# A change to a kernel

A Trainium2 kernel in raw Bass. Each change is traced through the code before it is run; then its result is given, and at the end why.

## The inputs

From the reference program:

~~~python
kernel_name = 'mk_flamingo_gated_d4_seqx_r8_4cd68b'
~~~

The reference program's inputs, by name, type and shape:

~~~text
x: float32 [16, 128, 128]
ctx_1024: float32 [16, 128, 128]
mask_1x1xSxS2_ik0: int32 [1, 1, 128, 128]
g_xattn: float32 [4]
g_ffn: float32 [4]
L0_ffn_Wr: float32 [128, 8]
L0_ffn_Wg: float32 [8, 128, 256]
L0_ffn_Wu: float32 [8, 128, 256]
L0_ffn_Wd: float32 [8, 256, 128]
L1_xattn_hW: float32 [128, 128]
L1_xattn_hb: float32 [128]
L1_xattn_cW: float32 [128, 128]
L1_xattn_cb: float32 [128]
L1_xattn_qW: float32 [128, 128]
L1_xattn_qb: float32 [128]
L1_xattn_kW: float32 [128, 128]
L1_xattn_kb: float32 [128]
L1_xattn_vW: float32 [128, 128]
L1_xattn_vb: float32 [128]
L1_xattn_oW: float32 [128, 128]
L1_xattn_ob: float32 [128]
L1_ffn_router_w: float32 [16, 128]
L1_ffn_bias: float32 [16]
L1_ffn_gate_w: float32 [16, 128, 128]
L1_ffn_up_w: float32 [16, 128, 128]
L1_ffn_down_w: float32 [16, 128, 128]
L1_ffn_sh_gate_w: float32 [128, 256]
L1_ffn_sh_up_w: float32 [128, 256]
L1_ffn_sh_down_w: float32 [256, 128]
L2_xattn_Wq: float32 [128, 128]
L2_xattn_bq: float32 [128]
L2_xattn_Wk: float32 [128, 128]
L2_xattn_bk: float32 [128]
L2_xattn_Wv: float32 [128, 128]
L2_xattn_bv: float32 [128]
L2_xattn_Wo: float32 [128, 128]
L2_xattn_bo: float32 [128]
L2_ffn_slot_init: float32 [64, 128]
L2_ffn_slot_scale: float32 [64, 1]
L2_ffn_w1: float32 [64, 256]
L2_ffn_b1: float32 [64]
L2_ffn_w2: float32 [64, 64]
L2_ffn_b2: float32 [64]
L2_ffn_gru_wih: float32 [384, 128]
L2_ffn_gru_whh: float32 [384, 128]
L2_ffn_gru_bih: float32 [384]
L2_ffn_gru_bhh: float32 [384]
L2_ffn_wv: float32 [128, 128]
L2_ffn_bv: float32 [128]
L2_ffn_wo: float32 [128, 128]
L2_ffn_bo: float32 [128]
L2_ffn_tau: float32 [1]
L3_xattn_w_q: float32 [128, 128]
L3_xattn_b_q: float32 [128]
L3_xattn_w_k: float32 [128, 128]
L3_xattn_b_k: float32 [128]
L3_xattn_w_v: float32 [128, 128]
L3_xattn_b_v: float32 [128]
L3_xattn_w_o: float32 [128, 128]
L3_xattn_b_o: float32 [128]
L3_ffn_gate_w: float32 [32, 128]
L3_ffn_gate_bias: float32 [32]
L3_ffn_w_gate: float32 [32, 64, 128]
L3_ffn_w_up: float32 [32, 64, 128]
L3_ffn_w_down: float32 [32, 128, 64]
L3_ffn_sh_gate: float32 [128, 128]
L3_ffn_sh_up: float32 [128, 128]
L3_ffn_sh_down: float32 [128, 128]
~~~

## The kernel

This version passes the check below. Parts that the changes do not touch are left out, as marked.

~~~python
from contextlib import ExitStack
import numpy as np
import concourse.bass as bass
from concourse import mybir
F32 = mybir.dt.float32
BF16 = mybir.dt.bfloat16
I32 = mybir.dt.int32
F32R = mybir.dt.float32r
ALU = mybir.AluOpType
ACT = mybir.ActivationFunctionType
AX = mybir.AxisListType
P = 128
# ... lines 13 to 29 left out
MOE = {
    1: dict(E=8, F=256, SH=0, K=2, GK=0),
    3: dict(E=16, F=128, SH=256, K=4, GK=2),
    7: dict(E=32, F=64, SH=128, K=8, GK=4),
# ... lines 34 to 39 left out
LAG = 8
GATES, UPS, ACTIVE, HIDDEN, BROADCAST = 2, 3, 3, LAG + 2, 6
MAIN = (1, 3, 4, 6, 7)
STEP = {p: NG * at for at, p in enumerate(MAIN)}
# ... lines 44 to 46 left out
SMALL = dict(
# ... lines 48 to 60 left out
CONST = dict(ident=(P, P), causal=(P, P), up=(P, 2 * P), rowmask=(P, HEAD_TILES))
def columns(table):
    at, n = {}, 0
    for name, (rows, cols) in table.items():
        at[name] = (rows, n, cols)
        n += cols
    return at, n
SMALL_AT, SMALL_N = columns(SMALL)
CONST_AT, CONST_N = columns(CONST)
FIRST_N = PHASES + MOE[1]["E"]
WIDE_AT = SMALL_AT["Wq4"][1]
class Place:
    def __init__(self):
        self.no, self.n0, self.r0, self.d0, self.k0 = {}, {}, {}, {}, {}
        n = r = d = k = 0
        for at, (p, m) in enumerate(MOE.items()):
            self.no[p], self.n0[p], self.r0[p], self.d0[p], self.k0[p] = NG * at, n, r, d, k
# ... lines 78 to 84 left out
PLACE = Place()
class Steps:
    def __init__(self, eng, sem):
        self.eng, self.sem, self.n = eng, sem, 0
    def add(self, instruction):
        instruction.then_inc(self.sem, 1)
        self.n += 1
        return self.n
    def settle(self, n=None):
        self.eng.wait_ge(self.sem, self.n if n is None else n)
# ... lines 95 to 99 left out
def build(nc, small_d, const_d, constb_d, x_d, ctx_d, mask_d, moe_d, out_d, wrow_d):
    with ExitStack() as ctx:
# ... lines 102 to 108 left out
        def sem(name):
            if name not in sems:
                sems[name] = ctx.enter_context(nc.semaphore(name))
            return sems[name]
# ... lines 113 to 124 left out
        def S(name, a=0, b=None):
            rows, at, cols = SMALL_AT[name]
            return small[0:rows, at + a:at + (cols if b is None else b)]
        def K(name):
            rows, at, cols = CONST_AT[name]
            return const[0:rows, at:at + cols]
# ... lines 131 to 166 left out
        def norm_stats(st, g):
            for j in range(GB):
                st.add(nc.vector.bn_stats(out=stats[:, j, :], in_=token_tile(g, j)))
            st.settle()
            for j in range(GB):
                st.add(nc.vector.bn_aggr(out=mv[:, j, :], in_=stats[:, j, :]))
            st.settle()
            nc.vector.tensor_scalar(var[:], mv[:, :, 1], LN_EPS, None, ALU.add).then_inc(sem("var_ready"), 1)
# ... lines 175 to 180 left out
        def finish_dve(dve, g, s):
            dve.wait_ge(sem("yt_ready"), s)
            nc.vector.tensor_tensor(X[:, bass.ds(g * TG, TG)], X[:, bass.ds(g * TG, TG)], T[:],
                                    ALU.add).then_inc(sem("x_updated"), 1)
            dve.wait_ge(sem("x_updated"), s)
        def finish_pe(pe, s):
            pe.wait_ge(sem("xhat_t_ready"), s + 1)
# ... lines 188 to 191 left out
        def norm_pe(pe, s, h):
            pe.wait_ge(sem("xhat_ready"), s + 1)
            if s > 1:
                pe.wait_ge(sem("x_updated"), s - 1)
# ... lines 196 to 198 left out
        def norm_act(act, s, h):
            act.wait_ge(sem("xt_ready"), s + 1)
            nc.scalar.copy(xhat_t[h][:], T[:]).then_inc(sem("xhat_t_ready"), 1)
        def result_act(act, p, s):
# ... lines 203 to 205 left out
            nc.scalar.activation(ysb[:], Y[:], ACT.Identity, bias=ybias[:, p:p + 1],
                                 scale=tgate[:, p:p + 1]).then_inc(sem("ysb_ready"), 1)
# ... lines 208 to 230 left out
        def p0_pe(pe):
# ... lines 232 to 237 left out
            def result(g):
# ... lines 239 to 249 left out
            result(0)
            result(1)
            norm_pe(pe, 0, 0)
            result(2)
            pe.wait_ge(sem("first_loaded"), 16)
            route_pe(pe, 1)
            result(3)
        def p0_dve(dve, st):
# ... lines 258 to 267 left out
            def apply(g):
                dve.wait_ge(sem("p0_rstd"), g + 1)
                for j in range(GB):
                    ins = v.tensor_scalar(xhat0[g][:, j * P:(j + 1) * P], token_tile(g, j),
                                          mv0[:, g, j, 0:1], rstd0[:, g, j:j + 1], ALU.subtract, ALU.mult)
                ins.then_inc(sem("p0_xhat"), 1)
# ... lines 274 to 279 left out
            def update(g):
                dve.wait_ge(sem("p0_out"), g + 1)
                x = X[:, g * TG:(g + 1) * TG]
                v.scalar_tensor_tensor(x, OUT0[g][:], tgate[:, 0:1], x, ALU.mult, ALU.add)\
                    .then_inc(sem("p0_updated"), 1)
                dve.wait_ge(sem("p0_updated"), g + 1)
# ... lines 286 to 288 left out
            apply(0)
            mask(0)
            apply(1)
# ... lines 292 to 294 left out
            update(0)
            norm_stats(st, 0)
            statistics(3)
            norm_apply(dve, 0, 0, 0)
            apply(2)
            mask(2)
            apply(3)
            mask(3)
            x_low_dve(dve, 1)
            update(1)
            update(2)
            for _ in route_dve(dve, st, 1):
                pass
            update(3)
        def p0_act(act):
# ... lines 310 to 316 left out
            scores_act(act, 1)
            for k in range(2):
                weights_hi(act, 1, 3, k)
        def p0_pool(pool, power):
# ... lines 321 to 329 left out
            power(0)
# ... lines 331 to 353 left out
        def setup_pe(pe, step):
            mm = nc.tensor.matmul
            if step == 0:
                pe.wait_ge(sem("weights_loaded"), 16)
                pe.wait_ge(sem("w_row_ready"), 1)
# ... lines 359 to 368 left out
            else:
                pe.wait_ge(sem("setup_read"), 2)
                pe.wait_ge(sem("logits_read"), PLACE.no[1] + 2)
# ... lines 372 to 378 left out
        def setup_dve(dve, st):
# ... lines 380 to 431 left out
            st.add(v.reciprocal(rtau[:], rtau[:]))
# ... lines 433 to 458 left out
        route = {}
        for p, m in MOE.items():
            E, NGR = m["E"], m["E"] // m["EG"]
            t = dict(
                vals=sb(f"vals{p}", [P, GB, E + 8 - m["K"]]), rep=sb(f"rep{p}", [P, GB, 8]),
                work=sb(f"work{p}", [P, GB, E + 8 - m["K"]]), m8=sb(f"m8_{p}", [P, GB, 8]),
                msk=sb(f"msk{p}", [P, GB, E]), sig=sb(f"sig{p}", [P, GB, E]),
                w=sb(f"w{p}", [P, GB, E]), tot=sb(f"tot{p}", [P, GB]), rec=sb(f"rec{p}", [P, GB]),
                comb=sb(f"comb{p}", [P, GB, E]))
            if not m["GK"]:
                t.update(r1=sb(f"r1_{p}", [P, GB, E]))
            if m["GK"]:
                t.update(
# ... lines 472 to 475 left out
            route[p] = t
# ... lines 477 to 492 left out
        def normed(dve, st, t, E, factor, eps):
# ... lines 494 to 498 left out
            st.add(v.reciprocal(t["rec"][:], t["tot"][:]))
# ... lines 500 to 503 left out
        def logits_of(p):
            return T[:, 0:GB * MOE[p]["E"]].rearrange("p (j e) -> p j e", j=GB)
        def route_top2(dve, st, p, g):
            m, t, v = MOE[p], route[p], nc.vector
            E, k = m["E"], PLACE.no[p] + g
            dve.wait_ge(sem("logits"), k + 1)
            v.tensor_copy(t["vals"][:, :, 0:E], logits_of(p)).then_inc(sem("logits_read"), 1)
            dve.wait_ge(sem("logits_read"), k + 1)
            yield
            yield from top_k(st, t["vals"], t["m8"], t["rep"], t["work"], m["K"])
            v.tensor_tensor(t["r1"][:], t["vals"][:, :, 0:E], t["m8"][:, :, 0:1].to_broadcast([P, GB, E]),
                            ALU.subtract).then_inc(sem("shifted"), 1)
            st.add(v.tensor_scalar(t["msk"][:], t["work"][:, :, 0:E], TAKEN, None, ALU.is_equal))
            st.settle()
            yield
            dve.wait_ge(sem("exp_ready"), k + 1)
            st.add(v.tensor_tensor(t["w"][:], t["sig"][:], t["msk"][:], ALU.mult))
            st.settle()
            yield from normed(dve, st, t, E, 1.0, 0.0)
        def route_groups(dve, st, p, g):
# ... lines 524 to 529 stand in the diff
            at = 0
            for d in (1, 2, 3):
                st.add(v.tensor_tensor(t["pair"][:, :, at:at + 4 - d], t["s"][:, :, 0:4 - d],
                                       t["s"][:, :, d:4], ALU.add))
                at += 4 - d
            st.settle()
            st.add(v.tensor_reduce(t["gv"][:, :, 0:NGR], t["pair"][:].rearrange("p (j n) e -> p j n e", j=GB),
                                   AX.X, ALU.max))
            st.settle()
            yield
# ... lines 540 to 560 left out
            st.add(v.tensor_tensor(t["w"][:], t["sig"][:], t["msk"][:], ALU.mult))
# ... lines 562 to 565 left out
        class Stream:
            def __init__(self, phases, ride):
                self.groups = [(p, g) for p in phases for g in range(NG)]
                self.first, self.chunks, self.at, self.ride = [], [], {}, {}
                for G, (p, g) in enumerate(self.groups):
                    self.first.append(len(self.chunks))
                    self.chunks += [(G, i) for i in range(MOE[p]["NC"])]
                self.n0 = PLACE.n0[phases[0]]
                end = len(self.groups) - 1
                for G, (p, g) in enumerate(self.groups):
                    NC = MOE[p]["NC"]
                    to = self.groups[G + 1][0] if G < end else None
                    if G == end:
                        table = dict(xt=1, query=3, key=6, value=9, result=LAG + 3) if ride else dict(result=LAG + 2)
# ... lines 580 to 586 stand in the diff
                        self.at[what, self.first[G] + i] = G
                    if G < end:
                        self.at["stats", self.first[G] + NC - 7] = G
                if ride:
                    for g in range(NG):
                        u = self.first[g + 1] + LAG + 4
                        for engine, table in RIDE.items():
                            for d, steps in table.items():
                                for what in steps:
# ... lines 596 to 602 left out
        RIDE = dict(
            pe={1: ("k",), 2: ("v",), 4: ("xt",), 5: ("q",), 6: ("score",), 10: ("turn",), 11: ("av",), 12: ("out",)},
            act={1: ("k",), 4: ("xt",), 5: ("q",), 7: ("exp",), 10: ("turn",)},
            dve={0: ("stats",), 2: ("v",), 3: ("apply",), 6: ("max",), 8: ("norm",), 11: ("add_q",), 12: ("update",)},
            pool={1: ("power",), 4: ("bias",)},
        )
        STREAMS = (Stream((1, 3), True), Stream((7,), False))
        def ride_pe(pe, g, what):
# ... lines 611 to 621 left out
            elif what == "xt":
# ... lines 623 to 635 left out
            elif what == "turn":
# ... lines 637 to 650 left out
        def ride_act(act, g, what):
# ... lines 652 to 654 left out
            elif what == "xt":
# ... lines 656 to 660 left out
            elif what == "exp":
                act.wait_ge(sem("ride_nb"), g + 1)
                for j in range(GB):
                    ins = nc.scalar.activation(pr2[:, tiles(j)], R[:, tiles(j)], ACT.Exp, bias=nb2[:, j:j + 1],
                                               scale=SCALE2, accum_out=rs2[:, j:j + 1])
# ... lines 666 to 669 left out
        def ride_dve(dve, st, g, what):
# ... lines 671 to 681 left out
            elif what == "apply":
# ... lines 683 to 695 left out
            elif what == "norm":
                dve.wait_ge(sem("ride_exp"), g + 1)
                st.add(v.reciprocal(ri2[:], rs2[:]))
# ... lines 699 to 710 left out
        def ride_pool(pool, g, what):
            gp = nc.gpsimd
            if what == "power":
# ... lines 714 to 724 left out
        def after_down(eng, p, g, i):
            if i == MOE[p]["NC"] - 1:
                eng.wait_ge(sem("y_ready"), STEP[p] + g + 1)
            else:
                eng.wait_ge(sem("down_mm"), PLACE.d0[p] + g * (MOE[p]["NC"] - 1) + i + 1)
        def route_pe(pe, p):
            pe.wait_ge(sem("xhat_t_ready"), STEP[p] + 1)
            for j in range(GB):
                ins = nc.tensor.matmul(logits_of(p)[:, j, :], xhat_t[0][:, j * P:(j + 1) * P], S(f"Wr{p}"),
                                       start=True, stop=True)
            ins.then_inc(sem("logits"), 1)
        def turn_pe(pe, p):
            pe.wait_ge(sem("comb_ready"), PLACE.no[p] + 1)
            for j in range(GB):
                ins = nc.tensor.transpose(T[0:MOE[p]["E"], j * P:(j + 1) * P], route[p]["comb"][:, j, :], ident)
            ins.then_inc(sem("turned"), 1)
        def x_high_act(act, p):
            act.wait_ge(sem("xhat_t_ready"), STEP[p] + 1)
            nc.scalar.copy(x_hi[0], xhat_t[0][:]).then_inc(sem("x_hi_ready"), 1)
        def scores_act(act, p, g=0):
            if MOE[p]["GK"]:
                act.wait_ge(sem("logits"), PLACE.no[p] + g + 1)
                nc.scalar.activation(route[p]["sig"][:], logits_of(p), ACT.Sigmoid)\
                    .then_inc(sem("logits_read"), 1)
            else:
                act.wait_ge(sem("shifted"), PLACE.no[p] + g + 1)
                nc.scalar.activation(route[p]["sig"][:], route[p]["r1"][:], ACT.Exp)\
                    .then_inc(sem("exp_ready"), 1)
        def turned_act(act, p, g=0):
            k = PLACE.no[p] + g
            act.wait_ge(sem("turned"), k + 1)
            if k:
                act.wait_ge(sem("w_stored"), 16 * k)
            nc.scalar.copy(w_row[0:MOE[p]["E"], :], T[0:MOE[p]["E"], :]).then_inc(sem("w_row_ready"), 1)
        def x_low_dve(dve, p):
            dve.wait_ge(sem("x_hi_ready"), PLACE.no[p] + 1)
            nc.vector.tensor_tensor(x_lo[0], xhat_t[0][:], x_hi[0].bitcast(F32), ALU.subtract)\
                .then_inc(sem("x_lo_ready"), 1)
        def route_dve(dve, st, p):
            return routing(dve, st, p, 0)
        def stream_down(pe, run, c):
# ... lines 766 to 777 left out
            else:
                pe.wait_ge(sem("weighted"), PLACE.r0[p] + g * m["NR"] + i - m["SHARED"] + 1)
# ... lines 780 to 783 left out
        def stream_pe(pe, run):
# ... lines 785 to 791 left out
            def logits(p, g):
                pe.wait_ge(sem("xhat_t_ready"), STEP[p] + g + 1)
                for j in range(GB):
                    ins = nc.tensor.matmul(logits_of(p)[:, j, :], xhat_t[g % 2][:, j * P:(j + 1) * P], S(f"Wr{p}"),
                                           start=True, stop=True)
                ins.then_inc(sem("logits"), 1)
            def turn(p, g):
                pe.wait_ge(sem("comb_ready"), PLACE.no[p] + g + 1)
                for j in range(GB):
                    ins = nc.tensor.transpose(T[0:MOE[p]["E"], j * P:(j + 1) * P], route[p]["comb"][:, j, :], ident)
                ins.then_inc(sem("turned"), 1)
# ... lines 803 to 807 left out
            def result(s):
# ... lines 809 to 812 left out
            for n in range(end + LAG - (REST if run is STREAMS[0] else 0)):
                if n < end:
                    G, i = run.chunks[n]
                    p, g = run.groups[G]
                    if i == 0:
                        pe.wait_ge(sem("x_lo_ready"), PLACE.no[p] + g + 1)
# ... lines 819 to 825 left out
                    if n >= UPS:
                        pe.wait_ge(sem("product_ready"), n0 + n - UPS + 1)
                    elif p == 1 and n == 2:
                        pe.wait_ge(sem("p0_updated"), 2)
                    product(B[GATES + n % UPS][:], 1, slice(at, at + P), x_hi[g % 2], x_lo[g % 2])\
                        .then_inc(sem("upper_mm"), 1)
                    if (p, n) == (1, 2):
                        turn(1, 0)
                    if p == 1 and n in SETUP_PE:
# ... lines 835 to 857 stand in the diff
                    compact_pe(pe, 4, 0, "q")
                if run.hook("key", n) is not None:
                    pe.wait_ge(sem("compact_lo_q"), 1)
                    compact_pe(pe, 4, 0, "k")
                if run.hook("value", n) is not None:
                    pe.wait_ge(sem("compact_lo_k"), 1)
                    values_pe(pe, 4, 0)
                G = run.hook("logits", n)
# ... lines 866 to 871 stand in the diff
                    p, g = run.groups[G]
                    if G + 1 == len(run.groups) and run is STREAMS[0]:
                        pe.wait_ge(sem("heads_v_ready"), 1)
                    elif G + 1 == len(run.groups):
                        pe.wait_ge(sem("w_row_ready"), PLACE.no[p] + g + 1)
                    else:
                        pe.wait_ge(sem("logits_read"), PLACE.no[p] + g + 2)
                    result(run.step(G))
                G = run.hook("turn", n)
                if G is not None:
                    p, g = run.groups[G + 1]
                    if run.step(G):
                        pe.wait_ge(sem("x_updated"), run.step(G))
                    else:
                        pe.wait_ge(sem("setup_read"), 3)
                    turn(p, g)
# ... lines 888 to 891 left out
        def stream_act(act, run):
            n0 = run.n0
            for n, (G, i) in enumerate(run.chunks):
                p, g = run.groups[G]
                if i == LAG and G > 0:
                    result_act(act, run.groups[G - 1][0], run.step(G) - 1)
                act.wait_ge(sem("gated_mm"), n0 + n + 1)
                if n >= ACTIVE:
                    act.wait_ge(sem("product_ready"), n0 + n - ACTIVE + 1)
# ... lines 901 to 912 stand in the diff
                    norm_act(act, s, s % 2)
                    if H + 1 < len(run.groups):
                        nc.scalar.copy(x_hi[s % 2], T[:]).then_inc(sem("x_hi_ready"), 1)
                for kq, what in (("q", "query"), ("k", "key")):
                    if run.hook(what, n - 1) is not None:
                        compact_act(act, 4, 0, kq)
                for late in (1, 4):
                    H = run.hook("logits", n - late)
                    if H is not None and late == (1 if MOE[run.groups[H + 1][0]]["GK"] else 4):
                        scores_act(act, *run.groups[H + 1])
                H = run.hook("turn", n - 1)
                if H is not None:
                    turned_act(act, *run.groups[H + 1])
# ... lines 926 to 934 left out
        for p, m in MOE.items():
            for k in range(PLACE.k0[p], PLACE.k0[p] + NG * m["NR"] // m["PER"]):
                LOADED[k] = LOADED.get(k - BROADCAST, 0) + 16 * max(1, P // m["F"])
        def tile_loaded(p, k):
            k += PLACE.k0[p]
            return sem(f"bcs_loaded{k % BROADCAST}"), LOADED[k]
        def moe_sp(sp, p, g, between=None):
            m, k0 = MOE[p], PLACE.no[p]
            NR, E, PER = m["NR"], m["E"], m["PER"]
            sp.wait_ge(sem("w_row_ready"), k0 + g + 1)
            sp.dma_start(wrow_d[k0 + g, 0:E, :], w_row[0:E, :]).then_inc(sem("w_stored"), 16)
            sp.wait_ge(sem("w_stored"), 16 * (k0 + g + 1))
            for r in range(NR // PER):
                k = g * NR // PER + r
                loaded, _ = tile_loaded(p, k)
                first = PLACE.k0[p] + k
                if first >= BROADCAST:
                    sp.wait_ge(sem("weighted"), FREED[first - BROADCAST])
                to = bcs[first % BROADCAST]
# ... lines 954 to 959 left out
                for step, q in (between or {}).get(r, ()):
# ... lines 961 to 964 left out
                    elif step == "upper":
                        sp.wait_ge(sem("upper_mm"), PLACE.n0[1] + 3 * MOE[1]["NC"] + min(PIECES[3][q][1], MOE[1]["NC"]))
# ... lines 967 to 978 left out
        for p, m in MOE.items():
            for k in range(NG * m["NR"] // m["PER"]):
                FREED[PLACE.k0[p] + k] = PLACE.r0[p] + m["PER"] * (k + 1)
        def stream_pool(pool, run):
            n0 = run.n0
            gp = nc.gpsimd
            def power(s):
                pool.wait_ge(sem("var_ready"), s + 1)
                gp.tensor_tensor(rstd[:], var[:], minus_half[:], ALU.pow).then_inc(sem("rstd_ready"), 1)
            def apply(s, js):
                pool.wait_ge(sem("rstd_ready"), s + 2)
                for j in js:
                    ins = gp.tensor_scalar(xhat[s % 2][:, j * P:(j + 1) * P], token_tile(s % NG, j),
                                           mv[:, j, 0:1], rstd[:, j:j + 1], ALU.subtract, ALU.mult)
                if GB - 1 in js:
                    ins.then_inc(sem("xhat_ready"), 1)
            power(run.step(1))
            apply(run.step(1), range(GB))
            for n, (G, i) in enumerate(run.chunks):
                p, g = run.groups[G]
                m = MOE[p]
                if i >= m["SHARED"]:
# ... lines 1001 to 1004 left out
                    gp.tensor_tensor(hid[(n0 + n) % HIDDEN], hid[(n0 + n) % HIDDEN],
                                     bcs[(PLACE.k0[p] + r // m["PER"]) % BROADCAST], ALU.mult)\
                        .then_inc(sem("weighted"), 1)
                H = run.hook("stats", n - 1)
                if H is not None and run.step(H) + 2 < LAST:
                    power(run.step(H) + 2)
                for j in range(GB):
                    H = run.hook("stats", n - 2 - j)
                    if H is not None and run.step(H) + 2 < LAST:
                        apply(run.step(H) + 2, (j,))
                for g, what in run.rides("pool", n):
                    ride_pool(pool, g, what)
                if run is STREAMS[0] and G + 1 == len(run.groups) and 11 <= i < 11 + HEAD_TILES:
                    one_head_pool(pool, 4, 0, 0, (i - 11,))
                if run is STREAMS[0] and n in SPLIT_POOL:
                    weights_lo(pool, gp, 3, *SPLIT_POOL[n], "w_lo3")
        def stream_dve(dve, st, run):
            n0 = run.n0
            st.restart()
            if run is STREAMS[0]:
# ... lines 1025 to 1032 stand in the diff
                if i == 0:
                    st.restart()
                dve.wait_ge(sem("sg_ready"), n0 + n + 1)
                dve.wait_ge(sem("upper_mm"), n0 + n + 1)
                up = B[GATES + n % UPS]
                if n >= HIDDEN:
                    before = run.chunks[n - HIDDEN]
                    after_down(dve, *run.groups[before[0]], before[1])
                nc.vector.tensor_tensor(hid[(n0 + n) % HIDDEN], sg[(n0 + n) % ACTIVE], up[:], ALU.mult)\
# ... lines 1042 to 1053 stand in the diff
                if run.hook("value", n - 1) is not None:
                    values_dve(dve, 4, 0)
                if p == 1 and n in (1, 2, 3, 4):
                    weights_lo(dve, nc.vector, 1, 2 + (n - 1) // 2, (n - 1) % 2, "w_lo1_dve")
                if p == 1 and n in SETUP_DVE:
                    next(setup, None)
                H = run.hook("xt", n - 1)
                if H is not None and H + 1 < len(run.groups):
                    h = run.step(H + 1) % 2
                    dve.wait_ge(sem("x_hi_ready"), PLACE.no[run.groups[0][0]] + H + 2)
                    nc.vector.tensor_tensor(x_lo[h], T[:], x_hi[h].bitcast(F32), ALU.subtract)\
                        .then_inc(sem("x_lo_ready"), 1)
                H = run.hook("logits", n - 1)
                if H is not None:
                    pieces = routing(dve, st, *run.groups[H + 1])
                next(pieces, None)
                H = run.hook("result", n)
# ... lines 1071 to 1073 left out
                H = run.hook("stats", n)
                if H is not None and run.step(H) + 2 < LAST:
                    norm_stats(st, (run.step(H) + 2) % NG)
# ... lines 1077 to 1098 left out
        SCALEH = float(DK) ** -0.5
# ... lines 1100 to 1115 left out
        def compact_pe(pe, p, g, kq):
            s0, e, _, _ = runs(p)
            if kq == "q":
                pe.wait_ge(sem("xhat_t_ready"), s0 + g + 1)
# ... lines 1120 to 1188 left out
        def divided_dve(dve, st, p, q):
# ... lines 1190 to 1194 left out
            st.add(v.reciprocal(rden[:, 0:n], back[:, :, DK]))
# ... lines 1196 to 1219 left out
        def heads_turned_act(act, p, g):
            _, e, _, _ = runs(p)
            act.wait_ge(sem("heads_oT_mm"), e + g + 1)
            nc.scalar.copy(oT[:], T[:]).then_inc(sem("heads_oT_ready"), 1)
        def output_pe(pe, p, g):
            _, e, _, _ = runs(p)
            pe.wait_ge(sem("heads_oT_ready"), e + g + 1)
# ... lines 1227 to 1229 left out
        CYCLES = 2 * NG
        ALL = CYCLES * NU
        S4 = STEP[4]
        FIRST = dict(rows=4, key=8, query=10, result=12, value=14)
        LATER = dict(rows=10, key=8, query=11, result=13, value=4)
        SLOT_STEPS = dict(
            mm=((1, "sv", 3), (2, "xt", 2), (2, "y", 3), (3, "hid", 2), (4, "yt", 3), (5, "logit", 2), (10, "in", 2),
                (12, "gx", 2), (13, "gn", 2), (14, "at", 2)),
            act=((1, "sv", 3), (2, "xt", 2), (2, "ysb", 3), (3, "hid", 2), (7, "exp", 2), (13, "rz", 2), (14, "at", 2),
                 (15, "n", 2)),
            dve=((0, "hn", 3), (1, "xhat", 2), (4, "x", 3), (6, "shift", 2), (8, "al", 2), (11, "gi", 2),
                 (12, "rzx", 2), (14, "nx", 2)))
        SLOT_COUNT = {}
        for e, steps in SLOT_STEPS.items():
            at = 0
            for c in range(2, 3 + NG):
                for t, what, d in steps:
                    if 0 <= c - d < NG:
                        at += 1
# ... lines 1249 to 1256 stand in the diff
            def score(u):
                c, t = divmod(u, NU)
                p, g = group(c)
                a, j = divmod(t, GB)
                w, q = width(p, a), u // GB
                if j == 0:
                    pe.wait_ge(sem("heads_k_each"), q + 1)
                    pe.wait_ge(sem(f"heads_q{a}"), 16 * COPIES * (c + 1))
                if u >= 2:
# ... lines 1266 to 1280 left out
            def turn(u):
                w = unit_width(u)
                pe.wait_ge(sem("heads_es_ready"), u + 1)
                if u:
                    pe.wait_ge(sem("heads_pt_ready"), u)
                else:
                    pe.wait_ge(sem("product_ready"), len(STREAMS[0].chunks))
                for i in range(4 * w // P):
                    c = slice(i * P, (i + 1) * P)
                    ins = nc.tensor.transpose(PT[:, c], es[u % 2][:, c], ident)
                ins.then_inc(sem("heads_pt_mm"), 1)
# ... lines 1292 to 1304 left out
                        val = vc[g % 2][:, j * (HEADS // 4) + 2 * (a - 2) + i // 2, :]
                    else:
                        val = vh[g % 2][:, j * HEADS + 4 * a + i, :]
                    ins = mm(PV[a % 2][VW * i:VW * (i + heads), j * w:(j + 1) * w], val,
                             pt[u % 2][:, i // heads * w:(i // heads + 1) * w], start=True, stop=True)
                ins.then_inc(sem("heads_pv_mm"), 1)
            def rows(c):
                if c == 0:
                    pe.wait_ge(sem("x_updated"), S4 - 1)
# ... lines 1314 to 1320 stand in the diff
                ins.then_inc(sem("xt_ready"), 1)
            def result(c):
                pe.wait_ge(sem("ysb_ready"), S4 + c)
# ... lines 1324 to 1330 stand in the diff
            for n in range(ALL + 3):
                c, t = divmod(n, NU)
                if n < ALL:
                    score(n)
                if 0 <= n - 1 < ALL:
                    shift(n - 1)
                if c < CYCLES:
                    at = steps_of(c)
                    p, g = group(c)
                    if t == 4 and 3 <= c < 3 + NG:
                        pe.wait_ge(sem("x_updated"), S4 + c - 1)
                        result5_pe(pe, c - 3)
                    if t == 6 and c > NG:
# ... lines 1344 to 1350 stand in the diff
                            pe.wait_ge(sem("up_ready"), c - NG)
                        elif c >= 3:
                            pe.wait_ge(*slots_done("dve", "x", c - 3))
                        elif c == 2:
                            pe.wait_ge(sem("x_updated"), S4 + 1)
                        else:
                            pe.wait_ge(sem("heads_v_ready"), 2)
                        heads_turned_pe(pe, *group(c - 1))
                    if t == at["key"] and c + 1 < CYCLES:
                        if c:
                            pe.wait_ge(sem("heads_oT_ready"), c)
                        else:
                            pe.wait_ge(sem("xhat_t_ready"), S4 + 2)
                        compact_pe(pe, *group(c + 1), "k")
                    if t == at["rows"]:
                        rows(c)
                    if t == at["query"] and c + 1 < CYCLES:
# ... lines 1368 to 1370 left out
                    if t == 9 and c > 0:
                        output_pe(pe, *group(c - 1))
                    if t == at["result"]:
                        result(c)
                    if t == at["value"] and c + 1 < CYCLES:
                        if c == 0:
                            pe.wait_ge(sem("x_updated"), S4)
                        elif 3 <= c < 3 + NG:
                            pe.wait_ge(*slots_done("act", "ysb", c - 3))
# ... lines 1380 to 1388 stand in the diff
                if 0 <= n - 3 < ALL:
                    weigh(n - 3)
                for q in (n // GB - 2, n // GB - 3):
                    if 0 <= q < ALL // GB and back_at(q) == n:
                        if q % QUADS == 2 and 3 <= c <= 2 + NG:
                            pe.wait_ge(*slots_done("act", "at", c - 3))
                        elif q % QUADS == 3 and c + 1 < CYCLES:
                            pe.wait_ge(sem("heads_v_ready"), c + 2)
                        back_pe(pe, group(q // QUADS)[0], q % (QUADS * NG))
                if n < REST:
                    stream_down(pe, STREAMS[0], len(STREAMS[0].chunks) - REST + n)
        def heads_act(act):
            for n in range(ALL + 3):
                c, t = divmod(n, NU)
                if c < CYCLES:
                    at = steps_of(c)
                    if t == 7 and c > 0:
                        heads_turned_act(act, *group(c - 1))
                    if t == at["key"] and c + 1 < CYCLES:
                        compact_act(act, *group(c + 1), "k")
                    if t == at["rows"]:
# ... lines 1410 to 1415 stand in the diff
                        result_act(act, group(c - 1)[0], S4 + c - 1)
                    slots_act(act, c, t)
                if n == REST + 2:
                    result_act(act, 3, S4 - 1)
                if n < ALL:
                    w = unit_width(n)
                    act.wait_ge(sem("shift_mm"), n + 1)
                    if n >= 2:
                        act.wait_ge(sem("heads_pt_mm"), n - 1)
                    nc.scalar.activation(es[n % 2][0:w, 0:4 * w], SC[n % 2][0:w, 0:4 * w], ACT.Exp,
                                         scale=SCALEH).then_inc(sem("heads_es_ready"), 1)
                u = n - 1
                if 0 <= u < ALL:
                    w = unit_width(u)
                    act.wait_ge(sem("heads_pt_mm"), u + 1)
                    if u == 0:
                        act.wait_ge(sem("product_ready"), len(STREAMS[0].chunks))
                    if u >= 2:
                        act.wait_ge(sem("heads_pv_mm"), u - 1)
                    nc.scalar.copy(pt[u % 2][:, 0:4 * w * w // P].rearrange("p (i q) -> p i q", q=w),
                                   PT[:, 0:4 * w].rearrange("p (i q) -> p i q", q=P)[:, :, 0:w])\
                        .then_inc(sem("heads_pt_ready"), 1)
# ... lines 1438 to 1444 stand in the diff
            sp.wait_ge(sem("compact_hi_q"), c + 1)
            sp.wait_ge(sem("compact_lo_q"), c + 1)
            if c:
                sp.wait_ge(sem("heads_score_mm"), NU * (c - 1) + GB * (a + 1))
            for k in range(COPIES):
                part = comp_hi["q"] if k < 2 else comp_lo["q"]
                sp.dma_start(qh[a][32 * k:32 * (k + 1), :].bitcast(F32), part[32 * a:32 * (a + 1), :].bitcast(F32))\
                    .then_inc(sem(f"heads_q{a}"), 16)
        def key_sp(sp, p, g, a):
# ... lines 1454 to 1463 left out
        def heads_sp(sp):
# ... lines 1465 to 1469 left out
            for c in range(1, CYCLES):
# ... lines 1471 to 1479 left out
                if c == 1:
                    sp.wait_ge(sem("y_ready"), S4)
# ... lines 1482 to 1499 left out
        def heads_pool(pool):
            def power(s):
                pool.wait_ge(sem("var_ready"), s + 1)
                nc.gpsimd.tensor_tensor(rstd[:], var[:], minus_half[:], ALU.pow).then_inc(sem("rstd_ready"), 1)
            def power5(f):
                pool.wait_ge(sem("var5_ready"), f + 1)
                nc.gpsimd.tensor_tensor(rstd5[:], var5[:], minus_half[:], ALU.pow).then_inc(sem("rstd5_ready"), 1)
            after_down(pool, 3, NG - 1, HID_EARLY)
            one_head_pool(pool, 4, 0, 1, (0,))
            power(S4 + 1)
# ... lines 1510 to 1522 stand in the diff
                    one_head_pool(pool, *group(c + 1), 1)
        def heads_dve(dve, st):
            v = nc.vector
            def apply(s):
                dve.wait_ge(sem("rstd_ready"), s + 2)
                for j in range(GB):
                    ins = v.tensor_scalar(xhat[s % 2][:, tiles(j)], token_tile(s % NG, j),
                                          mv[:, j, 0:1], rstd[:, j:j + 1], ALU.subtract, ALU.mult)
                ins.then_inc(sem("xhat_ready"), 1)
            def divide(n):
# ... lines 1533 to 1538 stand in the diff
                if t == 0:
                    st.restart()
                w = unit_width(n)
                dve.wait_ge(sem("heads_score_mm"), n + 1)
                v.tensor_reduce(mxh[n % 2][0:w, :], SC[n % 2][0:w, 0:4 * w].rearrange("p (i k) -> p i k", i=4),
                                AX.X, ALU.max).then_inc(sem("max_ready"), 1)
                if n == 0:
                    norm_stats(st, 1)
                if n == 2:
                    apply(S4 + 1)
                if t == 0 and c == 1:
                    v.memset(h5[SLOT_HID:SLOT_HID + 1, :], 1.0).then_inc(sem("ones_ready5"), 1)
                if t == 6 and c > NG:
                    upsample_dve(dve, c - 1 - NG)
                if t == at["key"] + 1 and c + 1 < CYCLES:
                    compact_dve(dve, *group(c + 1), "k")
                if t == at["query"] + 1 and c + 1 < CYCLES:
                    compact_dve(dve, *group(c + 1), "q")
                if t == at["result"]:
                    finish_dve(dve, (c + NG - 1) % NG, S4 + c)
                if t == at["value"] and c + 1 < CYCLES:
# ... lines 1560 to 1571 stand in the diff
            return bcs[i][0:rows, 0:cols]
        xhat5, xhat_t5, ysb5 = bank5(0), bank5(1), bank5(2)
        h5 = bank5(3, SLOT_HID + 1)
        at5, sv5 = bank5(4, SLOTS), bank5(5, SLOTS)
        lg5, wk5, e5, al5, ws5, gi5 = (area4.at_tile(i, [P, 2, NS])[:, h, :] for i in (3, 4, 8) for h in range(2))
        lg5, wk5, e5, al5 = (a.rearrange("p (j s) -> p j s", j=GB) for a in (lg5, wk5, e5, al5))
        rz5 = x_hi0.rearrange("p (c s) -> p c s", c=2)
        hn5 = x_lo0[:, 0:NS]
        t5 = sb("t5", [P, NS])
        m85 = sb("m85", [P, GB, 8])
# ... lines 1582 to 1595 left out
        def slots_pe(pe, c, t):
# ... lines 1597 to 1616 left out
            if t == 3 and f is not None:
                pe.wait_ge(*slots_done("act", "xt", f))
# ... lines 1619 to 1644 left out
        def slots_act(act, c, t):
# ... lines 1646 to 1649 left out
            if t == 2 and f is not None:
                act.wait_ge(*slots_done("mm", "xt", f))
                nc.scalar.copy(xhat_t5, Z[:]).then_inc(sem("slots_act"), 1)
            if t == 2 and old is not None:
# ... lines 1654 to 1656 left out
                nc.scalar.activation(ysb5, Y[:], ACT.Identity, bias=ybias[:, 5:6], scale=tgate[:, 5:6])\
# ... lines 1658 to 1664 left out
            elif t == 7:
                act.wait_ge(*slots_done("dve", "shift", f))
                nc.scalar.activation(e5, e5, ACT.Exp, scale=rtau[:]).then_inc(sem("slots_act"), 1)
            elif t == 13:
                act.wait_ge(*slots_done("dve", "rzx", f))
                nc.scalar.activation(rz5, rz5, ACT.Tanh, scale=0.5).then_inc(sem("slots_act"), 1)
# ... lines 1671 to 1676 left out
        def slots_dve(dve, st, c, t):
# ... lines 1678 to 1719 left out
            elif t == 8:
                dve.wait_ge(*slots_done("act", "exp", f))
# ... lines 1722 to 1728 left out
                st.add(v.reciprocal(rec5[:], tot5[:]))
# ... lines 1730 to 1732 left out
            elif t == 10:
# ... lines 1734 to 1736 left out
                st.add(v.reciprocal(ws5, ws5))
# ... lines 1738 to 1763 left out
        def _(sp):
# ... lines 1765 to 1785 left out
            for g in range(NG):
                sp.wait_ge(sem("x_updated"), LAST - NG + 1 + g)
# ... lines 1788 to 1791 left out
        def _(pool):
            gp = nc.gpsimd
            gp.memset(minus_half[:], -0.5).then_inc(sem("rstd_ready"), 1)
            for p, m in MOE.items():
                t = route[p]
# ... lines 1797 to 1808 left out
            def power(s):
                pool.wait_ge(sem("var_ready"), s + 1)
                gp.tensor_tensor(rstd[:], var[:], minus_half[:], ALU.pow).then_inc(sem("rstd_ready"), 1)
            p0_pool(pool, power)
# ... lines 1813 to 1830 left out
        def _(pe):
# ... lines 1832 to 1838 left out
            pe.wait_ge(sem("x_updated"), LAST - 1)
# ... lines 1840 to 1855 left out
def packed(table, at, n, arrays):
    out = np.zeros((P, n), np.float32)
    for name, (rows, start, cols) in at.items():
        out[0:rows, start:start + cols] = arrays[name]
    return out
def constants():
# ... lines 1862 to 1870 left out
    return dict(ident=np.eye(P, dtype=np.float32), causal=np.triu(np.ones((P, P), np.float32)),
                up=up2.reshape(P, 2 * P), rowmask=rowmask)
def layout(**inputs):
# ... lines 1874 to 1880 left out
    small = dict(
# ... lines 1882 to 1912 left out
    arrays = dict(
# ... lines 1914 to 1937 left out
~~~

## The check

Each version is built for the chip and then run in the instruction-level simulator with its race detector on. The run must end, and the outputs must be finite and agree with the reference within bounds. A version can fail by a data race, a semaphore race, a deadlock, NaN or inf, wrong values, a read of memory that it has not written, or a refusal by the build. The simulator fills memory that was never written with NaN and refuses most reads of bytes that still belong to an earlier tile.

## Change 1, to the kernel above

~~~diff
--- before.py
+++ after.py
@@ -524,6 +524,11 @@
             m, t, v = MOE[p], route[p], nc.vector
             E, NGR = m["E"], m["E"] // m["EG"]
             dve.wait_ge(sem("logits_read"), PLACE.no[p] + g + 1)
+            if (p, g) == (7, 0):
+                st.add(v.tensor_scalar(t["sig"][:], t["sig"][:], 1.0, None, ALU.add))
+                st.settle()
+                st.add(v.reciprocal(t["sig"][:], t["sig"][:]))
+                st.settle()
             st.add(v.tensor_tensor(t["s"][:].rearrange("p (j n) e -> p j (n e)", j=GB), t["sig"][:],
                                    S(f"rb{p}").unsqueeze(1).to_broadcast([P, GB, E]), ALU.add))
             st.settle()
@@ -580,7 +585,7 @@
                     else:
                         table = dict(xt=1, logits=4, result=LAG + 3, turn=NC - 2 if MOE[to]["GK"] else NC - 3)
                     if (p, g) == (7, 0):
-                        table.update(xt=7, logits=9)
+                        table.update(xt=1, logits=6)
                     if (p, g) == (1, 0):
                         table = dict(xt=8, logits=10, turn=NC)
                     for what, i in table.items():
@@ -835,23 +840,24 @@
                         setup_pe(pe, SETUP_PE.index(n))
                     if (p, n) == (7, 0):
                         back_pe(pe, 6, QUADS * NG - 1)
-                    elif (p, n) == (7, 1):
-                        pe.wait_ge(sem("logits_read"), PLACE.no[7] + 1)
+                    elif (p, n) == (7, 3):
+                        pe.wait_ge(sem("x_lo_ready"), PLACE.no[7] + 2)
                         upsample_pe(pe, NG - 1)
-                    elif (p, n) == (7, 2):
+                    elif (p, n) == (7, 4):
                         pe.wait_ge(sem("up_ready"), NG)
                         heads_turned_pe(pe, 6, NG - 1)
-                    elif (p, n) == (7, 3):
+                    elif (p, n) == (7, 5):
                         output_pe(pe, 6, NG - 1)
-                    elif (p, n) == (7, 5):
-                        turn(7, 0)
                 G = run.hook("xt", n)
                 if G is not None and run.step(G) + 1 < LAST:
                     s = run.step(G)
                     if s == 0:
                         pe.wait_ge(sem("setup_read"), 2)
                     p, g = run.groups[G]
-                    pe.wait_ge(sem("w_row_ready"), PLACE.no[p] + g + 1)
+                    if (p, g) == (7, 0):
+                        pe.wait_ge(sem("x_updated"), s - 1)
+                    else:
+                        pe.wait_ge(sem("w_row_ready"), PLACE.no[p] + g + 1)
                     normed(s + 1)
                 if run.hook("query", n) is not None:
                     pe.wait_ge(sem("wide_loaded"), 16)
@@ -866,6 +872,8 @@
                 if G is not None:
                     p, g = run.groups[G + 1]
                     pe.wait_ge(sem("x_lo_ready"), PLACE.no[p] + g + 1)
+                    if (p, g) == (7, 1):
+                        pe.wait_ge(sem("heads_oT_ready"), CYCLES)
                     logits(p, g)
                 G = run.hook("result", n)
                 if G is not None:
@@ -901,12 +909,10 @@
                 nc.scalar.activation(sg[(n0 + n) % ACTIVE], B[n % GATES][:], ACT.Silu).then_inc(sem("sg_ready"), 1)
                 if (p, n) == (1, 1):
                     turned_act(act, 1)
-                elif (p, n) == (7, 2):
+                elif (p, n) == (7, 4):
                     heads_turned_act(act, 6, NG - 1)
-                elif (p, n) == (7, 4):
+                elif (p, n) == (7, 6):
                     result_act(act, 6, run.step(0) - 1)
-                elif (p, n) == (7, 6):
-                    turned_act(act, 7)
                 H = run.hook("xt", n - 1)
                 if H is not None and run.step(H) + 1 < LAST:
                     s = run.step(H) + 1
@@ -1025,8 +1031,7 @@
                 norm_stats(st, 1)
                 pieces = iter(())
             else:
-                pieces = route_dve(dve, st, 7)
-                next(pieces)
+                pieces = iter(())
             setup = setup_dve(dve, st)
             for n, (G, i) in enumerate(run.chunks):
                 p, g = run.groups[G]
@@ -1042,12 +1047,8 @@
                     .then_inc(sem("product_ready"), 1)
                 if (p, n) == (7, 0):
                     divided_dve(dve, st, 6, QUADS * NG - 1)
-                elif (p, n) == (7, 1):
+                elif (p, n) == (7, 3):
                     upsample_dve(dve, NG - 1)
-                elif (p, n) == (7, 4):
-                    norm_stats(st, 1)
-                if (p, g) == (7, 0):
-                    next(pieces, None)
                 for kq, what in (("q", "query"), ("k", "key")):
                     if run.hook(what, n - 2) is not None:
                         compact_dve(dve, 4, 0, kq)
@@ -1249,8 +1250,10 @@
                         SLOT_COUNT[e, what, c - d] = at
         def slots_done(e, what, f):
             return sem(f"slots_{e}"), SLOT_COUNT[e, what, f]
+        FINAL = dict(rows=1, key=8, query=11, result=15, value=4)
+        ROUTE = dict(low=2, logits=3, exp=4, first=5, turn=12, row=13)
         def steps_of(c):
-            return LATER if c else FIRST
+            return FIRST if c == 0 else LATER if c + 1 < CYCLES else FINAL
         def heads_pe(pe):
             mm = nc.tensor.matmul
             pe.wait_ge(sem("constb_loaded"), 16)
@@ -1314,7 +1317,7 @@
                 elif c + 1 < CYCLES:
                     pe.wait_ge(sem("compact_lo_k"), c + 2)
                 else:
-                    pe.wait_ge(sem("heads_oT_ready"), c)
+                    pe.wait_ge(sem("x_updated"), S4 + c - 1)
                 pe.wait_ge(sem("xhat_ready"), S4 + c + 2)
                 for j in range(GB):
                     ins = nc.tensor.transpose(T[:, tiles(j)], xhat[(c + 1) % 2][:, tiles(j)], ident)
@@ -1324,7 +1327,7 @@
                 if c + 1 < CYCLES:
                     pe.wait_ge(sem("compact_lo_q"), c + 2)
                 else:
-                    pe.wait_ge(sem("xhat_t_ready"), S4 + c + 2)
+                    pe.wait_ge(sem("w_row_ready"), PLACE.no[7] + 1)
                 for j in range(GB):
                     ins = nc.tensor.transpose(T[:, tiles(j)], ysb[:, tiles(j)], ident)
                 ins.then_inc(sem("yt_ready"), 1)
@@ -1344,7 +1347,7 @@
                         if c < 3 + NG:
                             pe.wait_ge(*slots_done("dve", "x", c - 3))
                         else:
-                            pe.wait_ge(sem("x_updated"), S4 + c - 1)
+                            pe.wait_ge(sem("logits_read"), PLACE.no[7] + 1)
                         upsample_pe(pe, c - 1 - NG)
                     if t == 7 and c > 0:
                         if c > NG:
@@ -1380,9 +1383,11 @@
                         else:
                             pe.wait_ge(sem("heads_osb_ready"), QUADS * (c - 1) + 3)
                         values_pe(pe, *group(c + 1))
-                    if t == 15 and c + 1 == CYCLES:
-                        pe.wait_ge(sem("x_updated"), S4 + c)
+                    if t == ROUTE["logits"] and c + 1 == CYCLES:
                         route_pe(pe, 7)
+                    if t == ROUTE["turn"] and c + 1 == CYCLES:
+                        pe.wait_ge(sem("heads_oT_ready"), c)
+                        turn_pe(pe, 7)
                     slots_pe(pe, c, t)
                 if 0 <= n - 2 < ALL:
                     turn(n - 2)
@@ -1410,6 +1415,12 @@
                         norm_act(act, S4 + c + 1, (c + 1) % 2)
                         if c + 1 == CYCLES:
                             x_high_act(act, 7)
+                    if t == ROUTE["exp"] and c + 1 == CYCLES:
+                        act.wait_ge(sem("logits"), PLACE.no[7] + 1)
+                        nc.scalar.activation(route[7]["sig"][:], logits_of(7), ACT.Exp, scale=-1.0)\
+                            .then_inc(sem("logits_read"), 1)
+                    if t == ROUTE["row"] and c + 1 == CYCLES:
+                        turned_act(act, 7)
                     if t == at["query"] and c + 1 < CYCLES:
                         compact_act(act, *group(c + 1), "q")
                     if t == 9 and c > 0:
@@ -1438,7 +1449,6 @@
                 q = (n - 6) // GB
                 if n % GB == 2 and 0 <= q < ALL // GB:
                     os_act(act, group(q // QUADS)[0], q % (QUADS * NG))
-            scores_act(act, 7)
         def query_sp(sp, p, g, a):
             _, e, _, eu = runs(p)
             c = e + g
@@ -1510,13 +1520,15 @@
             one_head_pool(pool, 4, 0, 1, (1, 2, 3))
             for c in range(CYCLES):
                 one_head_pool(pool, *group(c), 2)
-                if c:
+                if c and c + 1 < CYCLES:
                     power(S4 + c + 1)
                 one_head_pool(pool, *group(c), 3)
                 if c >= NG:
                     weights_both(pool, 7, c - NG)
                 if c + 1 < CYCLES:
                     one_head_pool(pool, *group(c + 1), 0)
+                if c + 2 == CYCLES:
+                    power(S4 + CYCLES)
                 if 1 <= c <= NG:
                     power5(c - 1)
                 if c + 1 < CYCLES:
@@ -1533,6 +1545,7 @@
                 for q in (n // GB - 2, n // GB - 3):
                     if 0 <= q < ALL // GB and back_at(q) + 1 == n:
                         divided_dve(dve, st, group(q // QUADS)[0], q % (QUADS * NG))
+            pieces = route_dve(dve, st, 7)
             for n in range(ALL):
                 c, t = divmod(n, NU)
                 at = steps_of(c)
@@ -1560,12 +1573,20 @@
                     values_dve(dve, *group(c + 1))
                 slots_dve(dve, st, c, t)
                 divide(n)
-                if t == 5 and c:
+                if t == 5 and 0 < c < CYCLES - 1:
                     norm_stats(st, (c + 1) % NG)
-                if t == 9 and c:
+                if t == 9 and 0 < c < CYCLES - 1:
                     apply(S4 + c + 1)
-                if t == 12 and c + 1 == CYCLES:
+                if t == 10 and c + 2 == CYCLES:
+                    norm_stats(st, 0)
+                if t == 14 and c + 2 == CYCLES:
+                    apply(S4 + CYCLES)
+                if t == ROUTE["low"] and c + 1 == CYCLES:
                     x_low_dve(dve, 7)
+                if t >= ROUTE["first"] and c + 1 == CYCLES:
+                    next(pieces, None)
+                if t == 14 and c + 1 == CYCLES:
+                    norm_stats(st, 1)
             divide(ALL + 1)
         NS = GB * SLOTS
         def bank5(i, rows=P, cols=TG):
~~~

### Trace

1. Hunks in order.
 - `route_groups`: for (7,0), two DVE ops turn `sig` into 1/(1+sig).
 - Stream table: (7,0) gets `xt=1, logits=6`.
 - `stream_pe`: upsample, head turn and output move to n=3, 4, 5; `turn(7, 0)` is removed. The xt wait becomes `x_updated`, and logits gain `heads_oT_ready >= CYCLES`. All of this but the output concerns PSUM T.
 - `stream_act`: tail steps move to n=4 and 6; `turned_act(act, 7)` is removed.
 - `stream_dve`: `pieces` starts empty, upsample moves to n=3, and `norm_stats(st, 1)` is removed.
 - `FINAL` and `ROUTE` tables: the last cycle has rows 1 and result 15.
 - `heads_pe`: new waits in rows, result and upsample; `route_pe` at t=3, `turn_pe` at t=12.
 - `heads_act`: Exp at t=4, `turned_act` at t=13; `scores_act(act, 7)` is removed.
 - `heads_pool`: `power(S4+CYCLES)` moves to cycle CYCLES-2.
 - `heads_dve`: stats and apply move to t=10 and 14 of that cycle; `x_low_dve` at t=2, pieces from t=5, `norm_stats(st, 1)` at t=14 of the last cycle.

2. Sizes. SLOT_STEPS uses t up to 15 and GB=4 divides each unit, so NU=16 is taken. The `else` beside `c < 3 + NG` is the last cycle with NG=4, giving CYCLES=8 and c=7 last. STEP[7]=S4+8.

3. Is group 0 final when its new statistics run? `finish_dve(dve, (c + NG - 1) % NG, S4 + c)` at c=5 updates group 0 with phase 6, at t=13. `norm_stats(st, 0)` runs at c=6, t=10, later on the same queue. Group 1 is finished at c=6, t=13, and its statistics run at c=7, t=14. The values are right.

4. Are `mv`, `var` and `rstd` still in use then? `apply(S4+7)` at c=6, t=9 waits `rstd_ready >= S4+9`, so Pool has read `var`. Its reads of `mv` precede `bn_aggr` on DVE, with a settle on later DVE work between. Pool's next power waits `var_ready >= S4+9`, incremented after those applies. For S4+9 at c=7, t=14, `apply(S4+8)` has already waited for Pool. `xhat[0]` was last read by rows(5), before the finish that DVE waited on. Nothing is left open there.

5. Pool powers: S4+1 before the loop, S4+2..S4+7 for c=1..6, then S4+8 once at c=6. c=7 is excluded by `c + 1 < CYCLES`. The sequence has no gap or duplicate.
 Can Pool be stuck before that last power while DVE stands at c=6, t=14? It must pass `one_head_pool(group(7), 0)`. The keys for cycle 7 come from PE t=8 and DVE t=9, queries from t=11 and 12, all earlier. Even a wait for scores through t=15 is reachable, since DVE's max for t=14 is issued before `apply`. The waits inside `one_head_pool` and `weights_both` are left out.

6. T during c=7. rows at t=1 waits `x_updated >= S4+6`, so DVE has read the t=13 result of cycle 6. It also waits `xhat_ready >= S4+9`, supplied by the t=14 apply.
 `norm_act(S4+8, 0)` raises `xhat_t_ready` to S4+9, exactly what `route_pe` waits on at t=3. Its logits overwrite T after ACT's copy.
 Exp at t=4 waits `logits`, then raises `logits_read` to no[7]+1. PE upsample at t=6 waits on that value. The head turn at t=7 waits `up_ready >= 3`, and ACT's copy gives `heads_oT_ready=7`. `turn_pe` at t=12 waits 7. result at t=15 waits `w_row_ready`, raised by ACT at t=13. Every T overwrite has its reader's signal.

7. Does `turn_pe` deadlock on `comb_ready`? In the passing kernel PE stood at n=5 on this wait, with DVE able to make one initial `next` plus those for n=0..5: at most 7. The new loop gives t=5..12, 8 calls, before PE's block matters: score(12) is issued at the top of PE's iteration, and DVE needs `heads_score_mm >= n+1`. The new block contains no `yield`, so the count is unchanged. `divide(12)` needs only earlier back steps. Progress is possible.

8. New arithmetic. ACT writes exp(-x) from PSUM into `sig`; DVE waits `logits_read >= no[7]+1`, adds 1, settles, reciprocates, settles. This equals sigmoid, and both RAWs have the semaphore the Trainium skill demands under "The DRAIN you can't avoid". Operands are SBUF fp32. Groups 1 to 3 still get Sigmoid through `scores_act`, and the condition names (7,0) only. Is `sig` overwritten too early at stream n=7? ACT has passed `turned`, which follows `comb_ready`, so DVE's reads are over.

9. `x_hi0` and `x_lo0` double as `rz5` and `hn5`. Slot use ends in c=6 (`range(2, 3+NG)`), with `rz` at c=5. ACT writes `x_hi[0]` at c=7, t=1 after `xt_ready`, which follows DVE's c=6, t=14 apply. `x_low_dve` at t=2 waits `x_hi_ready`. Ordered.

10. Stream 7 start. n=0 needs `x_lo_ready >= no[7]+1`, met. At n=1, `x_updated >= S4+7` is met by DVE at c=7, t=15. Does `normed` demand S4+8, as `norm_pe` would? Its body is left out, but elsewhere xt=1 also precedes result=LAG+3, and the old xt=7 preceded result at 11, so it cannot wait for that update without hanging already.
 ACT copies at n=2, and DVE's `x_lo` at n=2 waits `x_hi_ready >= no[7]+2`. PE n=3 waits `x_lo_ready >= no[7]+2`; DVE's n=2 needs only upper_mm for chunk 2, issued. Upsample's DVE read at n=3 gives `up_ready` 4, ACT n=4 gives `heads_oT_ready` 8, and output n=5 reads oT. logits at n=6 wait 8. The T chain holds again.

11. `result_act(act, 6, ...)` moves to ACT n=6, before down matmuls reach n=8; `result(S4+8)` at n=11 waits `logits_read >= no[7]+2`, from ACT n=7. Routing pieces for (7,1) start at DVE n=7 rather than 10, ahead of the turn at NC-2. `comb` was read by PE in c=7, before. `next(iter(()), None)` is harmless.

12. Earlier writes outside T include `x_hi[1]`, `x_lo[1]` at n=2 instead of 8, and `w_row` at c=7 letting SP broadcast into `bcs` sooner. `bank5` uses of `bcs` end in c=6, and `moe_sp` keeps its `FREED` wait. Whether `x_hi[1]` or `bcs` alias a phase 6 tail buffer is in left-out allocation lines. `w_row` keeps its `w_stored` wait.

13. Weighing. No printed line gives a fault. The riskiest moved access is the logits matmul into T, now at t=3 of the last attention cycle, closed by `xhat_t_ready` before it and by PE's `pe.wait_ge(sem("logits_read"), PLACE.no[7] + 1)` after it. The residual risk is a hidden alias (a race) or a hidden Pool wait. The forecast is a pass.

Verdict before the run: it passes the check (chance of passing: 80 in 100).

### Result

The version passed the check. It also gave the right result on a Trainium2 chip.

## Why change 1 passed

A near version deadlocked:

~~~text
DeadlockException: Deadlock detected!
simulate(): machine quiescent with 9 timeline(s) still parked — deadlock:
  Core 0: DVE waits for ACT, ACT waits for PE, PE waits for DVE.
  Core 0: DVE is stuck at I-11312 (EventSemaphore, just before kernel.py:1046): sg_ready (Sem182) is 138 and must be >= 139. ACT I-3626 (Activation, kernel.py:909) would add 1, but ACT is stuck at it; 65 more instructions would add to it.
  Core 0: ACT is stuck at I-3626 (Activation, kernel.py:909): gated_mm (Sem181) is 138 and must be >= 139. PE I-8293 (Matmult, kernel.py:729) would add 1, but comes 7 instructions after I-8285, where PE is stuck; 65 more instructions would add to it.
[cut]
~~~

From that version to this one:

~~~diff
--- before.py
+++ after.py
@@ -856,5 +856,5 @@
                     p, g = run.groups[G]
                     if (p, g) == (7, 0):
-                        pe.wait_ge(sem("x_updated"), s)
+                        pe.wait_ge(sem("x_updated"), s - 1)
                     else:
                         pe.wait_ge(sem("w_row_ready"), PLACE.no[p] + g + 1)
~~~

The change moves the second routed group's transpose into T up from chunk 7 to chunk 1 of the last stream, by `table.update(xt=1, logits=6)`. The wait before it must prove that the previous reader of T has finished without asking for an update that comes later.

Here `run.step(0)` is S4+8. In the last attention cycle (c=7), `finish_dve(dve, (c + NG - 1) % NG, S4 + c)` at t=15 brings `x_updated` to S4+7 after reading T. So `pe.wait_ge(sem("x_updated"), s - 1)` is both sufficient and reachable.

The near version waited for `s`, S4+8. That update follows `result_act(act, 6, run.step(0) - 1)` at ACT chunk 6 and PE's `result` at chunk 11, both behind PE's wait at chunk 1.

Its message agrees. Streams 1 and 3 hold 4·(16+18)=136 chunks, and the last has 4·17=68. `gated_mm` at 138 means chunks 0 and 1 were issued, and the blocked one plus 65 more makes the remaining 66. PE is parked seven instructions before chunk 2's increment, ACT waits there for `gated_mm`, DVE for `sg_ready`. The message does not print PE's semaphore; likely it is `x_updated`. The rule comes from the code: a queue runs in order, so it cannot wait for an increment that depends on its own later instructions.

The trace in hindsight. Step 10 decided it: `x_updated` at S4+7 is available from t=15 of cycle 7, while S4+8 comes only after chunk 11. Step 6 supports it with the rest of the T chain.

Step 10 is false in "needs only upper_mm for chunk 2": DVE also waits `sg_ready >= n0 + n + 1`, that is n0+3, before the `x_lo` write. ACT issues that Silu before its copies at n=2, so the order still holds.

Step 7 is false in "at most 7". The old loop advanced `pieces` twice per chunk of (7,0), by the removed `next(pieces, None)` and by the unconditional one after the `logits` hook, so DVE could make 1 + 2·6 = 13 calls by n=5. The 8 calls of t=5..12 therefore do not follow from the old count. That they suffice depends on yields in left-out lines, and the pass shows it.

Steps 5, 10 and 12 rested partly on left-out bodies and allocations, step 2 on inferred sizes. The pass settles the doubts about Pool waits, `normed` and aliasing for the simulator; the correct chip run shows no harm there in that run.

To carry over. When a PSUM write is moved earlier in an in-order stream, work out the exact count its wait reaches: it must cover the last reader of the old contents, yet not include an update that needs later instructions of the same queue.
